# A change to a kernel

A Trainium2 kernel in raw Bass. Each change is traced through the code before it is run; then its result is given, and at the end why.

## The kernel

This version passes the check below. Parts that the changes do not touch are left out, as marked.

~~~python
from contextlib import ExitStack
import concourse.bass as bass
from concourse import mybir
ALU = mybir.AluOpType
ACT = mybir.ActivationFunctionType
AX_X = mybir.AxisListType.X
F32 = mybir.dt.float32
BF16 = mybir.dt.bfloat16
I32 = mybir.dt.int32
I16 = mybir.dt.int16
U8 = mybir.dt.uint8
P = 128
W_K = 12.0
EPS = 1e-12
LAYERS = 2
def ge(eng, sem, value):
    if isinstance(value, int) and value <= 0:
        return
    eng.wait_ge(sem, value)
def recommender_program(nc, items, inputs, alias, features, adj_row, adj_col, adj_val, emb,
                        w_1, w_2, glu1_w, glu1_b, glu2_w, out):
    B, L = items.shape
    N, D = emb.shape
    E = adj_row.shape[0]
    BT = B // P
    BUCKET = 256
    NB = -(-N // BUCKET)
    ROWS = NB * BUCKET
    COLS = E // P
    TAIL = E - COLS * P
    C = 8
    CA = 6
    SG = 8
    GR = -(-(COLS + 1) // (C * SG))
    R = 4
    NK = -(-(SG * C * P + NB * (R - 1)) // (R * P))
    LC = NK * R
    GC = SG * C
    H = GC // 2
    SKIP = NK // 2 + 1
    RANK = 19
    BIG = float(2 ** 23)
    KEPT = 7
    LAST = -(-(COLS + 1 - (GR - 1) * GC) // C)
    NKL = -(-(LAST * C * P + NB * (R - 1)) // (R * P)) // 2 * 2 + 1
    LCL = NKL * R
    SKIPL = NKL // 2 + 1
    FIRST = (LC - LCL) // (2 * R)
    Q = 4
    ECOLS = (GR * SG + Q) * C
    assert GR % 2 == 1 and C == 8 and NB == 49 and 1 < LAST < SG and SG % Q == 0
    assert SG * C * P + NB * (R - 1) + SKIP * R <= (P - 1) * LC and LC == 2 * (SKIP * R - 2)
    assert LAST * C * P + NB * (R - 1) + SKIPL * R <= (P - 1) * LCL and LCL == 2 * (SKIPL * R - 2)
    assert (LC - LCL) % (2 * R) == 0 and NKL < NK
    T = 24
    GT = -(-(E + GR * NB * (R - 1)) // P)
    NT = -(-GT // T) * T
    GST = NT // T
    NU = GT + NB - 1
    NP = -(-NU // T) * T
    NST = NP // T
    FAR = float(2 ** 20)
    APART = 5
    assert N + FAR + N < 2 ** 24 and (ROWS + P) <= 2 * L * D and P * NP + P < 2 ** 22
    SR, PR, LEAD = 8, 6, 6
    LINE = 4 * D
    HALF, AT_ONCE = P // 2, 32
    NOWN = GST - 2
    M = 4
    NU = -(-NU // M) * M
    PER = NU // M
    RING = 4 * T
    BEHIND = RING - (NB - 1)
    GRP4 = 4
    NGRP = -(-GT // GRP4)
    KEEP = NOWN // 4
    RW = 2 * L * D + D
    LATE, LATE_END = 4, 2
    assert T % M == 0 and NP - T < NU <= NP and NT - T < GT <= NT - GRP4 and BEHIND > (LATE + 4) * GRP4 and NOWN == GST - 2
    def passes_of(c):
        return min(T, NU - T * c) if isinstance(c, int) else T
    OPEN, NORMS = 5, 8
    assert NST // 2 - 1 == L // 2 and HALF % AT_ONCE == 0 and NST % 2 == 0 and NOWN % 4 == 0 and GST >= 8 and NST == NOWN + 4
    assert NT <= N and NST % 2 == 0 and SG % Q == 0 and D == P and 0 < TAIL < P and T % SR == 0 and T % PR == 0 and LEAD <= PR < SR
    LOOP = 2 * min(NST // 2 - 1, L // 2, NB // 2)
    LG = 4
    NG = -(-L // LG)
    NR = 4
    NS = -(-N // 512)
    REM = N - (NS - 1) * 512
    assert 2 * NG >= NS
    PC = [NP // 3 * n for n in range(4)]
    HELD = "a column is held between 0 and N - 1, and an unused slot's is its tile's number, below NT <= N; a line has 512 bytes"
    FITS = "a tile's offset is 256 times the buckets that begin at or before it, less one: 0 to ROWS - 256"
    def is_own(j):
        return j % T == T - 1 and 1 <= j // T <= NOWN
    def landed_of(layer, gi):
        c, q = divmod(gi, T // GRP4)
        whole = [16 * sum(1 for k in range(GST) for j in range(T * k + GRP4 * q, min(T * k + GRP4 * q + GRP4, GT)) if not is_own(j))]
        return layer * whole[0] + 16 * sum(1 for k in range(c + 1) for j in range(T * k + GRP4 * q, min(T * k + GRP4 * q + GRP4, GT))
                                           if not is_own(j))
    assert T % 4 == 0 and NP % 3 == 0 and NP // 3 <= 512 and NP - P * (NP // P) > 0 and P + NB - 1 <= 2 * P
    HERE = "a pass's tile has its rows in one of RING slots: 0 to RING - 1, times D"
    with ExitStack() as ctx:
        def sb(name, shape, dt=F32):
            return ctx.enter_context(nc.sbuf_tensor(name, shape, dt))
        def sem(name):
            return ctx.enter_context(nc.semaphore(name))
        slots = nc.dram_tensor("sorted_edges", [NT * P // R, 2 * R], F32).ap()
        table1 = nc.dram_tensor("table1", [ROWS, D], F32).ap()
        combined = nc.dram_tensor("combined", [ROWS + P * APART, D], F32).ap()
        acc = sb("acc", [P, ROWS])
        big = sb("big", [P, ROWS])
# ... lines 114 to 116 left out
        def carve(base, words, dt=F32):
            v = base[:, at[0]:at[0] + words]
            at[0] += words
            return v if dt == F32 else v.bitcast(dt)
        e_row = carve(big, ECOLS, I32)
        e_col = carve(big, ECOLS, I32)
# ... lines 123 to 128 left out
        at_c = big[:, 0:Q * C * 2 * LC].rearrange("p (h t w n) -> p h t w n", h=Q, t=C, w=2)
        assert Q * C * 2 * LC <= 4 * ECOLS
        pays = big[:, pay:pay + 2 * ECOLS].rearrange("p (w e) -> p e w", w=2)
        block_at = carve(big, NK * P)
        iota_c = carve(big, LC * C // 2, BF16).rearrange("p (c t) -> p c t", t=C)
        hot_c = carve(big, Q * LC * C // 2, BF16).rearrange("p (h c t) -> p h c t", h=Q, t=C)
# ... lines 135 to 273 left out
        bank = [ctx.enter_context(nc.psum_tensor(f"bank{i}", [P, 512], F32)) for i in range(8)]
        row_p = bank[0][:, 0:P]
        row_c = bank[1][:, 0:LC]
        def in_bank(bt, k, q):
            return bank[q + (2 * (k % 2) if bt == 0 else 0)]
        def octv(b):
            return bank[b][:, 0:NB * C].rearrange("p (b t) -> p b t", t=C)
        def group_bank(g):
            return bank[4 + 2 * (g % 2)]
# ... lines 283 to 287 left out
        s_blank = sem("s_blank")
        s_row = sem("s_row")
        s_lat = sem("s_lat")
        s_gate = sem("s_gate")
        s_init = sem("s_init")
        s_zero = sem("s_zero")
        s_v = sem("s_v")
        s_oh1 = sem("s_oh1")
        s_h = sem("s_h")
        s_red = sem("s_red")
        s_ls = sem("s_ls")
        s_lc = sem("s_lc")
        s_lcc = sem("s_lcc")
        s_tge = sem("s_tge")
        s_map = sem("s_map")
        s_mapv = sem("s_mapv")
        s_slot = sem("s_slot")
        s_low = sem("s_low")
        s_chk = sem("s_chk")
        s_pv = sem("s_pv")
        s_oh = sem("s_oh")
        s_pre = sem("s_pre")
        s_rk = sem("s_rk")
        s_hc = sem("s_hc")
        s_hp = sem("s_hp")
        s_val = sem("s_val")
        s_valv = sem("s_valv")
        s_pm = sem("s_pm")
        s_bg = sem("s_bg")
        s_dst = sem("s_dst")
        s_to = sem("s_to")
        s_gev = sem("s_gev")
        s_sct = sem("s_sct")
        s_free = sem("s_free")
        s_mtr = sem("s_mtr")
        s_mtc = sem("s_mtc")
        s_mta = sem("s_mta")
        s_meta = sem("s_meta")
        s_meta0 = sem("s_meta0")
        s_mr = sem("s_mr")
        s_mrdy = sem("s_mrdy")
        s_lines = sem("s_lines")
        s_line = [sem(f"s_line{h}") for h in range(4)]
        s_g = [sem(f"s_g{q}") for q in range(T // GRP4)]
        s_gd = sem("s_gd")
        s_S = [sem(f"s_S{m}") for m in range(M)]
        s_mm = [sem(f"s_mm{m}") for m in range(M)]
        s_acc = [sem(f"s_acc{m}") for m in range(M)]
        s_t1w = sem("s_t1w")
        s_eld = sem("s_eld")
        s_fld = sem("s_fld")
        s_fz = sem("s_fz")
        s_ea = sem("s_ea")
        s_ssq = sem("s_ssq")
        s_cmb = sem("s_cmb")
# ... lines 343 to 383 left out
        GRP = 7
        assert NB % GRP == 0
        FULL, LEFT = N // BUCKET, N % BUCKET
# ... lines 387 to 395 left out
        def _(sp):
# ... lines 397 to 416 left out
            def own_rows(source, first, h):
                for a in range(0, HALF, AT_ONCE):
                    _, starts = nc.values_load_multi_w_load_instructions(
                        own_at[2 * h:2 * h + 1, bass.ds(first + a, AT_ONCE)], engines=[mybir.EngineType.SP],
                        min_val=0, max_val=LINE * (N - 1), skip_runtime_bounds_check_because=HELD)
                    for p, begin in enumerate(starts):
                        sp.dma_start(msg_bytes[h][a + p:a + p + 1, :],
                                     source[bass.ds(begin, LINE)].rearrange("(o b) -> o b", o=1)).then_inc(s_line[h], 16)
            def own_tile(layer, source, r, h):
                if not (isinstance(r, int) and r < 4):
                    sp.wait_ge(s_mm[M - 1], r * (T // M) + (PER * layer - T // M))
                own_rows(source, (r - h) * (HALF // 4) - (0 if h else HALF), h)
            def own_tiles(layer, source):
                if layer:
                    sp.wait_ge(s_t1w, 16 * (NB // GRP))
                for r in range(1, 4):
                    own_tile(layer, source, r, r)
                with sp.Fori(1, KEEP) as i:
                    for h in range(4):
                        own_tile(layer, source, 4 * i + h, h)
                own_tile(layer, source, NOWN, 0)
            sp.wait_ge(s_mrdy, 3)
            own_tiles(0, emb_bytes)
            def table_rows(source, landed):
                sp.dma_start(big_rows[:, 0:FULL, :], source[0:FULL * BUCKET, :].rearrange("(b p q) d -> p b (q d)", p=P, q=2)
                             ).then_inc(landed, 16)
                sp.dma_start(big_rows[0:LEFT // 2, FULL, :],
                             source[FULL * BUCKET:N - 1, :].rearrange("(p q) d -> p (q d)", q=2)).then_inc(landed, 16)
                sp.dma_start(big_rows[LEFT // 2:LEFT // 2 + 1, FULL, 0:D], source[N - 1:N, :]).then_inc(landed, 16)
# ... lines 446 to 458 left out
            sp.wait_ge(s_copy, 2)
            sp.dma_start(copies, ring[:, ROWS:ROWS + D].unsqueeze(1).broadcast_to([P, APART, D])).then_inc(s_cw, 16)
            for bt in range(BT):
                for q in range(-(-NS // 2)):
# ... lines 463 to 472 left out
        def _(pool):
            pool.iota(iota_bc[:, :, :], [[1, NB], [0, GC]], base=0, channel_multiplier=0,
                      allow_small_or_imprecise_dtypes=True).then_inc(s_cst, 1)
            pool.memset(onesb[:, :], 1.0).then_inc(s_cst, 1)
            pool.memset(ones[:, :], 1.0).then_inc(s_cst, 1)
# ... lines 478 to 483 left out
            pool.memset(gate[:, :], 0.0).then_inc(s_gate, 1)
            pool.iota(slot_iota[:, :], [[P, NP]], base=0, channel_multiplier=1,
                      allow_small_or_imprecise_dtypes=True).then_inc(s_cst, 1)
            pool.iota(iota_p[:, :], [[1, P]], base=0, channel_multiplier=0,
                      allow_small_or_imprecise_dtypes=True).then_inc(s_cst, 1)
            pool.iota(iota_c[:, :, :], [[1, LC], [0, C]], base=-(LC // 2), channel_multiplier=0,
                      allow_small_or_imprecise_dtypes=True).then_inc(s_cst, 1)
            pool.iota(block_at[:, :], [[R, NK], [LC, P]], base=-SKIP * R, channel_multiplier=0,
                      allow_small_or_imprecise_dtypes=True).then_inc(s_cst, 1)
            pool.iota(block_id[:, :], [[1, NK]], base=-SKIP, channel_multiplier=NK,
                      allow_small_or_imprecise_dtypes=True).then_inc(s_cst, 1)
            pool.iota(iota_r[:, :].rearrange("p (q n) -> p q n", q=2), [[1, 2], [2, P]], base=0, channel_multiplier=0,
                      allow_small_or_imprecise_dtypes=True).then_inc(s_cst, 1)
            pool.iota(iota_l[:, :], [[1, L]], base=0, channel_multiplier=0,
                      allow_small_or_imprecise_dtypes=True).then_inc(s_cst, 1)
            pool.iota(copy_at[:, :], [[0, 1]], base=ROWS, channel_multiplier=APART,
                      allow_small_or_imprecise_dtypes=True).then_inc(s_cst, 1)
            pool.wait_ge(s_cst, 12)
            pool.memset(block_id[0:1, 0:SKIP], FAR).then_inc(s_cst, 1)
            pool.iota(blank[:, :, 0:1], [[BUCKET, NT], [0, 1]], base=0, channel_multiplier=0,
                      allow_small_or_imprecise_dtypes=True).then_inc(s_blank, 1)
            pool.memset(blank[:, :, 1:2], 0.0).then_inc(s_blank, 1)
            def opened(n, waits):
                pool.wait_ge(s_gate, n + 1)
                for s, v in waits:
                    ge(pool, s, v)
                pool.tensor_tensor(gate[:, 0:1], gate[:, 1:2], gate[:, 1:2], ALU.add).then_inc(s_gate, 1)
            def scatter(g, h, blocks=NK, skip=0):
                opened(g, [(s_gev, g + 3), (s_to, g + 2)])
                for k in range(blocks):
                    pool.indirect_dma_start(slots, bass.IndirectOffsetOnAxis(block_to[:, h, k:k + 1], 0),
                                            moved[:, h, (skip + k) * R:(skip + k + 1) * R, :].rearrange("p r w -> p (r w)"), None,
                                            bounds_check=NT * P // R - 1, oob_is_err=False).then_inc(s_sct, 16)
                pool.wait_ge(s_free, g + 3)
                pool.wait_ge(s_sct, 16 * (NK * g + blocks))
                pool.tensor_tensor(gate[:, 2:3], gate[:, 1:2], gate[:, 1:2], ALU.add).then_inc(s_free, 1)
            pool.wait_ge(s_ls, 1)
            pool.iota(block_at_l[:, :], [[R, NKL], [LCL, P]], base=-SKIPL * R, channel_multiplier=0,
                      allow_small_or_imprecise_dtypes=True).then_inc(s_lat, 1)
            pool.iota(block_id_l[:, :], [[1, NKL]], base=-SKIPL, channel_multiplier=NKL,
                      allow_small_or_imprecise_dtypes=True).then_inc(s_lat, 1)
            pool.wait_ge(s_lat, 2)
            pool.memset(block_id_l[0:1, 0:SKIPL], FAR).then_inc(s_lat, 1)
            pool.sem_inc(s_free, 3)
            pool.wait_ge(s_zero, 16)
            with pool.Fori(0, GR // 2) as i:
                for h in range(2):
                    scatter(2 * i + h, h)
            scatter(GR - 1, 0, NKL, FIRST)
            def group_landed(layer, gi):
                c, q = divmod(gi, T // GRP4)
                pool.wait_ge(s_g[q], landed_of(layer, gi))
                if is_own(T * c + GRP4 * q + GRP4 - 1):
                    pool.wait_ge(s_line[c % 4], 16 * P)
                    pool.sem_clear(s_line[c % 4])
                pool.sem_inc(s_gd, 1)
            def known(gi):
                return max(0, gi + 1 - (LATE if gi < NGRP - LATE else LATE_END))
            def gather_group(layer, source, gi):
                for past in range(known(gi - 1), known(gi)):
                    group_landed(layer, past)
                if gi % 2 == 0 and GRP4 * gi >= RING:
                    pool.wait_ge(s_mm[M - 1], PER * layer + (GRP4 * gi + 2 * GRP4 - BEHIND) // M)
                for j in range(GRP4 * gi, min(GRP4 * gi + GRP4, GT)):
                    if is_own(j):
                        continue
                    pool.indirect_dma_start(msg[:, j % RING, :], None, source,
                                            bass.IndirectOffsetOnAxis(m_col[:, j:j + 1], 0)).then_inc(s_g[gi % (T // GRP4)], 16)
            for layer, source in enumerate((emb, table1)):
                pool.wait_ge(s_mrdy, 1)
                if layer:
                    pool.wait_ge(s_t1w, 16 * (NB // GRP))
                for gi in range(NGRP):
                    if layer == 0 and gi == T // GRP4:
                        pool.wait_ge(s_mrdy, 3)
# ... lines 559 to 563 left out
            for bt in range(BT):
                half = bt % 2
                for l in range(L):
                    if l % LG == 0:
                        k = l // LG
                        if bt == 0:
                            ge(pool, s_gnT, min(NB, NORMS * (k - OPEN)))
                        else:
                            ge(pool, s_x, NG * bt + k - OPEN)
                        if bt >= 2:
                            pool.wait_ge(s_wd, L * (bt - 2) + min(L, LG * (k + 1)))
                    pool.indirect_dma_start(seq[:, half, l, :], None, combined,
                                            bass.IndirectOffsetOnAxis(sidi[:, l, bt:bt + 1], 0)
                                            ).then_inc(s_sq[half * NG + l // LG], 16)
        @block.scalar
        def _(act):
# ... lines 580 to 596 left out
            act.wait_ge(s_lcc, 1)
            act.activation(bank[6][:, 0:2 * LC], ones[:, 0:1].broadcast_to([P, 2 * LC]), ACT.Copy, scale=0.0).then_inc(s_az, 1)
            act.activation(bank[7][:, 0:NK], ones[:, 0:1].broadcast_to([P, NK]), ACT.Copy, scale=0.0).then_inc(s_az, 1)
            def evacuate(g, h):
                act.wait_ge(s_free, g + 2)
                act.copy(moved[:, h, :, :].rearrange("p c w -> p w c"),
                         group_bank(h)[:, 0:2 * LC].rearrange("p (w c) -> p w c", w=2)).then_inc(s_gev, 1)
            def payloads(g, s, h):
                n, r = SG * g + s, s % Q
                act.wait_ge(s_hc, n + 1)
                act.wait_ge(s_pm, n + 1)
                act.copy(idle[:, r:r + 1], ones[:, 0:1])
                for t in range(CA):
                    if s == 1 and t == C // 4:
                        act.wait_ge(s_pm, SG * g + Q)
                        evacuate(g - 1, 1 - h)
                    for q, what in enumerate((code, e_val)):
# ... lines 614 to 620 left out
            for s in range(LAST):
                payloads(GR - 1, s, 0)
            act.wait_ge(s_pm, SG * (GR - 1) + LAST + Q)
            evacuate(GR - 1, 0)
            def fetch(layer, c, h):
                ge(act, s_mm[M - 1], PER * layer + (T // M * (c - 1) if not isinstance(c, int) or c else -(passes_of(NST - 1) // M)))
                act.copy(mlo[:, h * T:(h + 1) * T], m_lo[:, bass.ds(c * T, T)])
                act.copy(mval[:, h * T:(h + 1) * T], m_val[:, bass.ds(c * T, T)]).then_inc(s_mr, 1)
            act.wait_ge(s_to, GR + 1)
            act.activation(acc[:, :], ones[:, 0:1].broadcast_to([P, ROWS]), ACT.Copy, scale=0.0).then_inc(s_az, 1)
            act.copy(bank[7][:, 0:BUCKET], iota_r[:, :]).then_inc(s_row, 1)
            for m in range(-(-NP // P)):
# ... lines 633 to 642 left out
            def own_rows(source, first, h):
                for a in range(0, HALF, AT_ONCE):
                    _, starts = nc.values_load_multi_w_load_instructions(
                        own_at[2 * h + 1:2 * h + 2, bass.ds(first + a, AT_ONCE)], engines=[mybir.EngineType.Activation],
                        min_val=0, max_val=LINE * (N - 1), skip_runtime_bounds_check_because=HELD)
                    for p, begin in enumerate(starts):
                        act.dma_start(msg_bytes[h][HALF + a + p:HALF + a + p + 1, :],
                                      source[bass.ds(begin, LINE)].rearrange("(o b) -> o b", o=1)).then_inc(s_line[h], 16)
            def round_rows(layer, source, r, k):
                fetch(layer, r, k % 2)
                own_rows(source, (r - k) * (HALF // 4) - (0 if k else HALF), k)
            def layer_rounds(layer, source):
                own_rows(source, 0, 1)
                for r in range(2, 4):
                    round_rows(layer, source, r, r)
                with act.Fori(1, KEEP) as i:
                    for k in range(4):
                        round_rows(layer, source, 4 * i + k, k)
                round_rows(layer, source, NOWN, 0)
                for c in range(NOWN + 1, NST):
                    fetch(layer, c, c % 2)
# ... lines 664 to 687 left out
            def tanh_step(bt, k):
                m, w = NG * bt + k, min(LG, L - LG * k)
                act.wait_ge(s_z, m + 1)
                ge(act, s_y, NG * (bt - 1) + k + 1)
                for j in range(w):
                    l = LG * k + j
                    last = act.activation(nh1[:, l * P:(l + 1) * P], in_bank(bt, k, 1)[:, j * P:(j + 1) * P],
                                          ACT.Tanh, bias=posb[:, L - 1 - l:L - l])
                last.then_inc(s_th, 1)
            def read_in(bt, k):
                if bt >= BT:
                    return
                m, w = NG * bt + k, min(LG, L - LG * k)
                if k < NG:
                    act.wait_ge(s_x, m + 1)
                    ge(act, s_z, m - 1)
                    act.copy(xT[:, m % 2, 0:w * P], in_bank(bt, k, 0)[:, 0:w * P]).then_inc(s_xc, 1)
                if k:
                    tanh_step(bt, k - 1)
            for k in range(NG + 1):
                read_in(0, k)
            for w in range(BT + 1):
                for k in range(NG):
# ... lines 711 to 716 left out
                    if w and 2 * k < NS:
                        m = (-(-NS // 2)) * (w - 1) + k
                        n = 512 if 2 * k < NS - 1 else REM
                        act.wait_ge(s_sc, NS * (w - 1) + 2 * k + 1)
                        ge(act, s_out[m % 4], 16 * (m // 4))
                        act.copy(ostage[:, m % 4, 0:n], bank[5][:, 0:n]).then_inc(s_sca, 1)
                read_in(w + 1, NG)
# ... lines 724 to 727 left out
        def _(dve):
# ... lines 729 to 735 left out
            def link(ins):
                chain[0] += 1
                ins.then_inc(s_v, 1)
                dve.wait_ge(s_v, chain[0])
# ... lines 740 to 744 left out
            def hot_buckets(g):
                dve.tensor_tensor(hot_b[:, :, :], iota_bc[:, :, :],
                                  bkt[:, bass.ds(g * GC, GC)].unsqueeze(1).broadcast_to([P, NB, GC]),
                                  ALU.is_equal).then_inc(s_oh, 1)
            def count_group(g):
                dve.tensor_tensor(kept[:, g, :, :] if g < KEPT else tally[:, g % 2, :, :], iota_bc[:, :, :],
                                  bkt[:, g * GC:(g + 1) * GC].unsqueeze(1).broadcast_to([P, NB, GC]),
                                  ALU.is_equal).then_inc(s_oh1, 1)
            count_group(0)
# ... lines 754 to 765 left out
            for g in range(GR):
                last = dve.tensor_tensor_scan(gcum[:, g, :], ones[:, 0:NB], gpad[:, g, :], 0.0, ALU.mult, ALU.add)
            link(last)
            dve.tensor_copy(lstart[:, 0:GR, NB:NB + 1], gcum[:, :, NB - 1:NB])
            link(dve.tensor_tensor(lstart[:, 0:GR, 0:NB], gcum[:, :, :], gpad[:, :, :], ALU.subtract))
            link(dve.tensor_reduce(tot[:, :], gpad[:, :, :].rearrange("p g b -> p b g"), AX_X, ALU.add))
            link(dve.tensor_tensor_scan(cum[:, :], ones[:, 0:NB], tot[:, :], 0.0, ALU.mult, ALU.add))
            link(dve.tensor_tensor(start[:, :], cum[:, :], tot[:, :], ALU.subtract))
            dve.wait_ge(s_zero, 16)
            link(dve.tensor_copy(gofs[:, 0, :], start[:, :]))
            for g in range(1, GR):
                link(dve.tensor_tensor(gofs[:, g, :], gofs[:, g - 1, :], gpad[:, g - 1, :], ALU.add))
            dve.memset(delta[:, :, NB:NB + 1], FAR)
            link(dve.tensor_tensor(delta[:, :, 0:NB], gofs[:, :, :], lstart[:, 0:GR, 0:NB], ALU.subtract))
            link(dve.tensor_scalar(delta[:, :, :], delta[:, :, :], 1.0 / R, None, ALU.mult))
            dve.tensor_copy(dstep[:, :, 0:1], delta[:, :, 0:1])
            dve.tensor_tensor(dstep[:, :, 1:NB + 1], delta[:, :, 1:NB + 1], delta[:, :, 0:NB], ALU.subtract).then_inc(s_ls, 1)
            link(dve.tensor_single_scalar(bkt_i, e_row, BUCKET - 1, ALU.bitwise_and))
            link(dve.tensor_scalar(col_f, e_col, 0.0, float(N - 1), ALU.max, ALU.min))
            link(dve.scalar_tensor_tensor(code, col_f, float(BUCKET), bkt_i, ALU.mult, ALU.add))
            link(dve.scalar_tensor_tensor(code, bkt, 0.0, code, ALU.is_ge, ALU.mult))
            dve.wait_ge(s_lc, 1)
            dve.tensor_copy(lscol[:, :], bank[5][0:NB + 1, 0:GR])
            dve.tensor_copy(dscol[:, :], bank[5][0:NB + 1, GR:2 * GR]).then_inc(s_lcc, 1)
            def hot_columns(g, s, h):
                n, r = SG * g + s, s % Q
                dve.wait_ge(s_val, CA * n + CA)
                dve.tensor_tensor(hot_c[:, r, :, :], row_c.unsqueeze(2).broadcast_to([P, LC, C]),
                                  place_c[:, h, s * C:(s + 1) * C].unsqueeze(1).broadcast_to([P, LC, C]),
                                  ALU.is_equal).then_inc(s_hc, 1)
            def hot_partitions(g, s, h):
                n, r = SG * g + s, s % Q
                dve.wait_ge(s_pm, n + 1)
                dve.tensor_tensor(at_p[:, r, :, :], row_p.unsqueeze(1).broadcast_to([P, C, P]),
                                  place_p[:, h, s * C:(s + 1) * C].unsqueeze(2).broadcast_to([P, C, P]),
                                  ALU.is_equal).then_inc(s_hp, 1)
            def last_columns(g, s):
                n, r = SG * g + s, s % Q
                dve.wait_ge(s_hc, n + 1)
                dve.tensor_tensor(at_c[:, r, CA:C, :, :],
                                  hot_c[:, r, :, CA:C].rearrange("p n t -> p t n").unsqueeze(2).broadcast_to([P, C - CA, 2, LC]),
                                  pays[:, bass.ds(n * C + CA, C - CA), :].unsqueeze(3).broadcast_to([P, C - CA, 2, LC]),
                                  ALU.mult).then_inc(s_valv, 1)
            def edges_before(g):
                dve.wait_ge(s_pre, g + 1)
                dve.tensor_reduce(ahead[:, :], octv(5), AX_X, ALU.add).then_inc(s_rk, 1)
            def first_places(g):
                dve.wait_ge(s_rk, RANK * g + 1)
                dve.scalar_tensor_tensor(first[:, :], ahead[:, :], 1.0,
                                         lstart[:, bass.ds(g, 1), 0:NB].rearrange("p o b -> p (o b)"),
                                         ALU.add, ALU.add).then_inc(s_rk, 1)
            def first_rounded(g):
                dve.wait_ge(s_rk, RANK * g + 2)
                dve.tensor_scalar(round_1[:, :], first[:, :], 1.0 / P, BIG, ALU.mult, ALU.add).then_inc(s_rk, 1)
            def first_high(g):
                dve.wait_ge(s_rk, RANK * g + 3)
                dve.tensor_scalar(pairs[:, :, 0:1], round_1[:, :].unsqueeze(2), BIG, None, ALU.subtract).then_inc(s_rk, 1)
            def first_low(g):
                dve.wait_ge(s_rk, RANK * g + 4)
                dve.scalar_tensor_tensor(pairs[:, :, 1:2], pairs[:, :, 0:1], -float(P), first[:, :].unsqueeze(2),
                                         ALU.mult, ALU.add).then_inc(s_rk, 1)
            def pair_counts(g, hot):
                dve.tensor_tensor(pairs[:, :, 2:H + 2], hot[:, :, 0:H], hot[:, :, H:GC], ALU.add).then_inc(s_rk, 1)
            def lane_scan(g):
                dve.wait_ge(s_rk, RANK * g + 6)
                dve.tensor_tensor_scan(summed[:, :, :].rearrange("p b t -> p (b t)"),
                                       carry[:, :, :].rearrange("p b t -> p (b t)"),
                                       pairs[:, :, :].rearrange("p b t -> p (b t)"), 0.0, ALU.mult, ALU.add
                                       ).then_inc(s_rk, 1)
            def second_of_pair(g, hot):
                dve.wait_ge(s_rk, RANK * g + 7)
                dve.tensor_tensor(lane[:, :, H:GC], summed[:, :, 2:H + 2], hot[:, :, H:GC], ALU.mult).then_inc(s_rk, 1)
            def first_of_pair(g, hot):
                dve.tensor_tensor(lane[:, :, 0:H], summed[:, :, 2:H + 2], hot[:, :, H:GC], ALU.subtract).then_inc(s_rk, 1)
            def own_bucket(g, hot):
                dve.wait_ge(s_rk, RANK * g + 9)
                dve.tensor_tensor(lane[:, :, 0:H], lane[:, :, 0:H], hot[:, :, 0:H], ALU.mult).then_inc(s_rk, 1)
            def fold(g, step):
                rows = (49, 25, 13, 7, 4, 2, 1)
                half, skip = rows[step] // 2, rows[step + 1]
                dve.wait_ge(s_rk, RANK * g + 10 + step)
                if skip > 1:
                    last = dve.tensor_tensor(lane[:, 0:half, :], lane[:, 0:half, :],
                                             lane[:, skip:skip + half, :], ALU.add)
                else:
                    last = dve.tensor_tensor(posf[:, :], lane[:, 0, :], lane[:, 1, :], ALU.add)
                last.then_inc(s_rk, 1)
            def place_rounded(g, width):
                dve.wait_ge(s_rk, RANK * g + 16)
                dve.tensor_scalar(round_2[:, :], posf[:, :], (1.0 / width) * (1.0 + 2.0 ** -16), BIG, ALU.mult, ALU.add
                                  ).then_inc(s_rk, 1)
            def place_partition(g, h):
                dve.wait_ge(s_rk, RANK * g + 17)
                dve.tensor_scalar(place_p[:, h, :], round_2[:, :], BIG, None, ALU.subtract).then_inc(s_rk, 1)
            def place_column(g, h, width):
                dve.wait_ge(s_rk, RANK * g + 18)
                dve.scalar_tensor_tensor(place_c[:, h, :], place_p[:, h, :], -float(width), posf[:, :],
                                         ALU.mult, ALU.add).then_inc(s_rk, 1)
            def begun_buckets(g, grid, blocks):
                dve.tensor_copy(dsnow[:, :], dscol[:, bass.ds(g, 1)])
                dve.tensor_scalar(begun[0:NB + 1, 0:blocks * P], grid[0:NB + 1, :], lscol[:, bass.ds(g, 1)], None,
                                  ALU.is_ge).then_inc(s_bg, 1)
            def targets(g, h, number, blocks):
                dve.wait_ge(s_dst, g + 2)
                dve.wait_ge(s_free, g + 2)
                dve.tensor_tensor(block_to[:, h, 0:blocks], bank[7][:, 0:blocks], number[:, :], ALU.add).then_inc(s_to, 1)
            def sort_group(g, h, width=LC, hot=hot_b):
                for s in range(SG):
                    if s == 0 and hot is hot_b:
                        hot_buckets(g + 1)
                    elif s == 3:
                        edges_before(g + 1)
                    elif s == 4:
                        first_high(g + 1)
                    elif s == 5:
                        second_of_pair(g + 1, hot)
                        first_of_pair(g + 1, hot)
                        own_bucket(g + 1, hot)
                    elif s == 6:
                        fold(g + 1, 2)
                    elif s == 7:
                        fold(g + 1, 5)
                    if s == 0:
                        dve.wait_ge(s_rk, RANK * g + RANK)
                    hot_columns(g, s, h)
                    hot_partitions(g, s, h)
                    if s == 3:
                        first_places(g + 1)
                    elif s == 4:
                        first_low(g + 1)
                    elif s == 5:
                        fold(g + 1, 0)
                    elif s == 6:
                        fold(g + 1, 3)
                    elif s == 7:
                        place_rounded(g + 1, width)
                    last_columns(g, s)
                    if s == 1:
                        targets(g - 1, 1 - h, block_id, NK)
                    elif s == 2:
                        begun_buckets(g, block_at, NK)
                    elif s == 3:
                        first_rounded(g + 1)
                    elif s == 4:
                        pair_counts(g + 1, hot)
                        lane_scan(g + 1)
                    elif s == 5:
                        fold(g + 1, 1)
                    elif s == 6:
                        fold(g + 1, 4)
                    elif s == 7:
                        place_partition(g + 1, 1 - h)
                        place_column(g + 1, 1 - h, width)
            dve.wait_ge(s_lcc, 1)
            dve.tensor_copy(row_c, iota_c[:, :, 0]).then_inc(s_row, 1)
            dve.wait_ge(s_row, 2)
            dve.sem_inc(s_val, Q * CA)
            edges_before(0)
            first_places(0)
            first_rounded(0)
            first_high(0)
            first_low(0)
            pair_counts(0, kept[:, 0])
            lane_scan(0)
# ... lines 930 to 932 left out
            for step in range(6):
                fold(0, step)
            place_rounded(0, LC)
            place_partition(0, 0)
            place_column(0, 0, LC)
            for g in range(KEPT - 1):
                sort_group(g, g % 2, LC, kept[:, g + 1])
            with dve.Fori(KEPT // 2, GR // 2 - 1) as i:
                for h in range(2):
                    sort_group(2 * i + h, h)
# ... lines 943 to 946 left out
            for s in range(LAST):
                hot_columns(GR - 1, s, 0)
                hot_partitions(GR - 1, s, 0)
                last_columns(GR - 1, s)
                if s == 0:
                    targets(GR - 2, 1, block_id, NK)
                    begun_buckets(GR - 1, block_at_l, NKL)
            targets(GR - 1, 0, block_id_l, NKL)
# ... lines 955 to 981 left out
            dve.tensor_scalar(tile_ge, slot_iota[0:NB, :], coef[0:NB, 3:4], None, ALU.is_ge).then_inc(s_tge, 1)
            dve.wait_ge(s_pm, SG * (GR - 1) + LAST + Q)
            for n in range(3):
                a, b = PC[n], PC[n + 1]
# ... lines 986 to 1008 left out
            def low_rows(a, b, w):
                rows = sorted_rows[0:w, a:b, :, 0]
                link(dve.tensor_copy(low_i[0:w, a:b, :], rows))
                link(dve.tensor_single_scalar(low_i[0:w, a:b, :], low_i[0:w, a:b, :], BUCKET - 1, ALU.bitwise_and))
                return dve.tensor_copy(rows, low_i[0:w, a:b, :])
            def code_columns(m):
                w = min(P, NT - P * m)
                dve.wait_ge(s_mtr, m + 1)
                return dve.tensor_copy(m_code[:, m * P:m * P + w], bank[m % 2][:, 0:w])
            def valid_weights(m):
                w = min(P, NP - P * m)
                dve.wait_ge(s_chk, m + 1)
                dve.tensor_tensor(m_val[:, m * P:m * P + w], bank[5 + m % 2][:, 0:w], m_val[:, m * P:m * P + w],
                                  ALU.mult).then_inc(s_pv, 1)
# ... lines 1023 to 1057 left out
            def one_hot(layer, it, u):
                if u % T == 0:
                    dve.wait_ge(s_mr, it * 2 + (NST * layer + u // T + 1))
                dve.tensor_scalar(onehot[:, u % SR, :], bank[7][:, 0:BUCKET], mlo[:, u:u + 1], mval[:, u:u + 1],
                                  ALU.is_equal, ALU.mult).then_inc(s_S[u % M], 1)
# ... lines 1063 to 1076 left out
            def session_rows(l, v):
                dve.wait_ge(s_v, v + l)
                for bt in range(BT):
                    last = dve.scalar_tensor_tensor(junkl[:, bt, :], iota_l[:, :], al_f[:, bt, bass.ds(l, 1)],
                                                    it_n[:, bt, :], ALU.is_equal, ALU.mult,
                                                    accum_out=sidf[:, bass.ds(l, 1), bt])
                last.then_inc(s_v, 1)
            def add_embeddings(c):
                dve.wait_ge(s_acc[M - 1], PER + T // M * (c + 1) + 1)
                dve.tensor_tensor(acc[:, bass.ds(2 * D * c, 2 * D)], acc[:, bass.ds(2 * D * c, 2 * D)],
                                  big[:, bass.ds(2 * D * c, 2 * D)], ALU.add).then_inc(s_ea, 1)
            def turns(layer, it, n):
                return it * (2 * T // M) + (PER * layer + n)
            def round_step(layer, c, it, h, last=False):
                _, offs = nc.values_load_multi_w_load_instructions(
                    tile_off[:, bass.ds(c * T, T)], engines=[mybir.EngineType.DVE],
                    min_val=0, max_val=ROWS - BUCKET, skip_runtime_bounds_check_because=FITS)
                for u in range(passes_of(c)):
# ... lines 1095 to 1097 left out
                    if layer and u == 0:
                        dve.wait_ge(s_ea, c + 2 if not isinstance(c, int) else min(c, NB) + 2)
                    dve.wait_ge(s_acc[before], turns(layer, it, (s - 1) // M + 1 + (before == M - 1)))
                    add = dve.tensor_tensor(acc[:, bass.ds(off, BUCKET)], acc[:, bass.ds(off, BUCKET)],
# ... lines 1102 to 1206 left out
            for w in range(BT + 1):
# ... lines 1208 to 1213 left out
                for k in range(NG):
                    if w < BT:
                        m, n = NG * w + k, min(LG, L - LG * k)
                        dve.wait_ge(s_y, m + 1)
                        ge(dve, s_sg, m - 1)
                        dve.tensor_tensor(ysum[:, m % 2, 0:n * P].rearrange("p (l n) -> p l n", n=P),
                                          bank[2 + m % 2][:, 0:n * P].rearrange("p (l n) -> p l n", n=P),
                                          bias2[:, :].unsqueeze(1).broadcast_to([P, n, P]), ALU.add).then_inc(s_ya, 1)
                    if w and k == 0:
                        dve.wait_ge(s_sT, w)
# ... lines 1224 to 1227 left out
                    if w and 2 * k + 1 < NS:
                        m = (-(-NS // 2)) * (w - 1) + k
                        dve.wait_ge(s_sc, NS * (w - 1) + 2 * k + 2)
                        ge(dve, s_out[m % 4], 16 * (m // 4))
                        dve.tensor_copy(ostage[:, m % 4, 512:1024], bank[6][:, :]).then_inc(s_scv, 1)
                if w < BT:
# ... lines 1234 to 1246 left out
        def _(pe):
# ... lines 1248 to 1252 left out
            pe.wait_ge(s_wTc, 3)
            pe.matmul(bank[6][:, 0:L], w1a[:, :], eT[:, :], start=True, stop=True).then_inc(s_pos, 1)
            pe.wait_ge(s_posc, 1)
            for g in range(GR):
                pe.wait_ge(s_oh1, g + 1)
                for s in range(SG):
                    last = pe.matmul(group_bank(g)[:, 0:NB * C], onesb[:, :],
                                     (kept[:, g, :, :] if g < KEPT else tally[:, g % 2, :, :])[:, :, s * C:(s + 1) * C],
                                     start=(s == 0), stop=(s == SG - 1))
                last.then_inc(s_h, 1)
            pe.wait_ge(s_ls, 1)
            for g in range(GR):
                pe.matmul(bank[5][0:NB + 1, g:g + 1], lstart[0:1, g, :], ones[0:1, 0:1], start=True, stop=True)
                last = pe.matmul(bank[5][0:NB + 1, GR + g:GR + g + 1], dstep[0:1, g, :], ones[0:1, 0:1],
                                 start=True, stop=True)
            last.then_inc(s_lc, 1)
            pe.wait_ge(s_lcc, 1)
            def edges_before(g, hot):
                if hot is hot_b:
                    pe.wait_ge(s_oh, g - KEPT + 1)
                for s in range(SG):
                    last = pe.matmul(octv(5), lower[:, :], hot[:, :, s * C:(s + 1) * C],
                                     start=(s == 0), stop=(s == SG - 1))
                last.then_inc(s_pre, 1)
            def permute(g, s, h, steps):
                n, r = SG * g + s, s % Q
                if s == 0:
                    pe.wait_ge(s_gev, g + 1)
                pe.wait_ge(s_hp, n + 1)
                for t in range(C):
                    if t < CA:
                        pe.wait_ge(s_val, Q * CA + CA * n + t + 1)
                    elif t == CA:
                        pe.wait_ge(s_valv, n + 1)
                    last = pe.matmul(group_bank(h)[:, 0:2 * LC], at_p[:, r, t, :],
                                     at_c[:, r, t, :, :].rearrange("p w c -> p (w c)"),
                                     start=(s == 0 and t == 0), stop=(s == steps - 1 and t == C - 1))
                last.then_inc(s_pm, 1)
            def bucket_steps(g, blocks=NK):
                pe.wait_ge(s_bg, g + 1)
                for k in range(blocks):
                    last = pe.matmul(bank[7][:, k:k + 1], begun[0:NB + 1, k * P:(k + 1) * P], dsnow[:, :],
                                     start=True, stop=True)
                last.then_inc(s_dst, 1)
            pe.wait_ge(s_az, 2)
            pe.sem_inc(s_dst, 1)
            pe.sem_inc(s_gev, 1)
            pe.sem_inc(s_pm, Q)
            edges_before(0, kept[:, 0])
            def sort_group(g, h, hot):
                for s in range(SG):
                    permute(g, s, h, SG)
                    if s == 0:
                        edges_before(g + 1, hot)
                    elif s == 4:
                        bucket_steps(g)
            for g in range(KEPT - 1):
                sort_group(g, g % 2, kept[:, g + 1])
            with pe.Fori(KEPT // 2, GR // 2) as i:
                for h in range(2):
                    sort_group(2 * i + h, h, hot_b)
# ... lines 1314 to 1319 left out
            for k in range(4):
                for n in range(3):
# ... lines 1322 to 1324 left out
                    if k < 3:
                        ins = pe.matmul(bank[(n, (3, 5, 6)[n])[k % 2]][:, 0:b - a], coef[0:NB, k:k + 1].broadcast_to([NB, P]),
                                        tile_ge[:, a:b], start=True, stop=True)
                    else:
                        ins = pe.matmul(bank[(3, 5, 6)[n]][0:1, 0:b - a], ones[0:NB, 0:1], tile_ge[:, a:b], start=True, stop=True)
                    ins.then_inc(s_map, 1)
            def turned(m):
                w = min(P, NT - P * m)
                ge(pe, s_mtc, m - 1)
                pe.transpose(bank[m % 2][:, 0:w], sorted_rows[0:w, m, :, 0], ident[0:w, 0:w]).then_inc(s_mtr, 1)
            def pass_chunk(m):
                w = min(P, NP - P * m)
                h = min(P, NT - P * m)
                ge(pe, s_mta, m - 1)
                ge(pe, s_pv, m - 1)
                for q in range(2):
                    last = pe.matmul(bank[2 + m % 2 + 3 * q][:, 0:w], sorted_rows[0:h, m, :, q], pick[0:h, m, 0:w],
                                     start=True, stop=(m == 0))
                    if m:
                        last = pe.matmul(bank[2 + m % 2 + 3 * q][:, 0:w], sorted_rows[:, m - 1, :, q], pick[:, m - 1, P:P + w],
                                         start=False, stop=True)
                last.then_inc(s_chk, 1)
            pe.wait_ge(s_mapv, 9)
# ... lines 1348 to 1360 left out
            def products(layer, c, it, h):
                n = passes_of(c)
                _, offs = nc.values_load_multi_w_load_instructions(
                    slot_off[:, bass.ds(c * T, T)], engines=[mybir.EngineType.PE],
                    min_val=0, max_val=(RING - 1) * D, skip_runtime_bounds_check_because=HERE)
                _, need = nc.values_load_multi_w_load_instructions(
# ... lines 1367 to 1386 left out
            pe.matmul(bank[4][:, 3 * P:3 * P + D], ident[:, row:row + 1].broadcast_to([P, P]),
                      ring[:, 2 * D * FULL + side * D:2 * D * FULL + (side + 1) * D], start=True, stop=True).then_inc(s_copy, 1)
            for g in range(NB):
                pe.wait_ge(s_gn, g + 1)
# ... lines 1391 to 1394 left out
            def first_product(bt, k):
                m, w = NG * bt + k, min(LG, L - LG * k)
                pe.wait_ge(s_xc, m + 1)
                ge(pe, s_th, m if bt else m - 1)
                pe.matmul(in_bank(bt, k, 1)[:, 0:w * P], w1b[:, :], xT[:, m % 2, 0:w * P], start=True, stop=True).then_inc(s_z, 1)
            def rows_in(bt, k):
                if bt >= BT:
                    return
                m, w = NG * bt + k, min(LG, L - LG * k)
                pe.wait_ge(s_sq[bt % 2 * NG + k], 16 * w * (bt // 2 + 1))
                ge(pe, s_xc, m if bt else m - 1)
                for j in range(w):
                    last = pe.transpose(in_bank(bt, k, 0)[:, j * P:(j + 1) * P], seq[:, bt % 2, LG * k + j, :], ident[:, :])
                last.then_inc(s_x, 1)
            def read_out(bt, k):
                m, w = NG * bt + k, min(LG, L - LG * k)
                pe.wait_ge(s_sg, m + 1)
                ge(pe, s_bm, m - 1)
                for j in range(w):
                    last = pe.matmul(bank[(4, 7)[m % 2]][:, j:j + 1], nh2[:, m % 2, j * P:(j + 1) * P], w2c[:, :],
                                     start=True, stop=True)
                last.then_inc(s_bt, 1)
            def scores(bt, n):
                if bt < 0 or n >= NS:
                    return
                w = 512 if n < NS - 1 else REM
                if n % 2:
                    ge(pe, s_scv, (NS // 2) * bt + n // 2)
                else:
                    ge(pe, s_sca, (-(-NS // 2)) * bt + n // 2)
                pe.matmul(bank[5 + n % 2][:, 0:w], selT[:, :], acc[:, 512 * n:512 * n + w],
                          start=True, stop=True).then_inc(s_sc, 1)
            for k in range(NG):
                rows_in(0, k)
# ... lines 1429 to 1431 left out
            for w in range(BT + 1):
                if w < BT:
# ... lines 1434 to 1436 left out
                    pe.wait_ge(s_hsc, w + 1)
                    pe.matmul(bank[7][:, P:2 * P], g2T[:, :], hsT[:, :], start=True, stop=True).then_inc(s_p2, 1)
                for k in range(NG):
                    if w < BT:
# ... lines 1441 to 1449 left out
                        pe.matmul(bank[2 + m % 2][:, 0:n], g1T[:, :], nh1[:, k * LG * P:k * LG * P + n],
                                  start=True, stop=True).then_inc(s_y, 1)
                    rows_in(w + 1, k)
                    if w and k == 0:
# ... lines 1454 to 1465 left out
_INS = ["r_items", "r_inputs", "r_alias_inputs", "L0_rec_item_features", "L0_rec_adj_row", "L0_rec_adj_col",
        "L0_rec_adj_val", "L0_rec_emb", "L0_rec_w_1", "L0_rec_w_2", "L0_rec_glu1_w", "L0_rec_glu1_b", "L0_rec_glu2_w"]
def kernel(**inputs):
# ... lines 1469 to 1474 left out
    for name in _INS:
        a = _np.ascontiguousarray(inputs[name])
        arrays[f"in_{name}"] = a
        args.append(nc.dram_tensor(f"in_{name}", a.shape, _mybir.dt.from_np(a.dtype), kind="ExternalInput").ap())
    shape = (inputs["r_items"].shape[0], inputs["L0_rec_emb"].shape[0])
    args.append(nc.dram_tensor("scores", shape, _mybir.dt.float32, kind="ExternalOutput").ap())
# ... lines 1481 to 1484 left out
~~~

## The check

Each version is built for the chip and then run in the instruction-level simulator with its race detector on. The run must end, and the outputs must be finite and agree with the reference within bounds. A version can fail by a data race, a semaphore race, a deadlock, NaN or inf, wrong values, a read of memory that it has not written, or a refusal by the build. The simulator fills memory that was never written with NaN and refuses most reads of bytes that still belong to an earlier tile.

## Change 1, to the kernel above

~~~diff
--- before.py
+++ after.py
@@ -47,6 +47,8 @@
     SKIPL = NKL // 2 + 1
     FIRST = (LC - LCL) // (2 * R)
     Q = 4
+    LENT = {5: 3, 11: 5}
+    LENT_STEPS = (3, 5, SG - 1)
     ECOLS = (GR * SG + Q) * C
     assert GR % 2 == 1 and C == 8 and NB == 49 and 1 < LAST < SG and SG % Q == 0
     assert SG * C * P + NB * (R - 1) + SKIP * R <= (P - 1) * LC and LC == 2 * (SKIP * R - 2)
@@ -312,6 +314,7 @@
         s_hp = sem("s_hp")
         s_val = sem("s_val")
         s_valv = sem("s_valv")
+        s_valg = sem("s_valg")
         s_pm = sem("s_pm")
         s_bg = sem("s_bg")
         s_dst = sem("s_dst")
@@ -508,12 +511,24 @@
                 for s, v in waits:
                     ge(pool, s, v)
                 pool.tensor_tensor(gate[:, 0:1], gate[:, 1:2], gate[:, 1:2], ALU.add).then_inc(s_gate, 1)
-            def scatter(g, h, blocks=NK, skip=0):
+            def last_columns(g, s):
+                n, r = SG * g + s, s % Q
+                pool.wait_ge(s_hc, n + 1)
+                pool.wait_ge(s_pm, n + 1)
+                pool.tensor_tensor(at_c[:, r, CA:C, :, :],
+                                   hot_c[:, r, :, CA:C].rearrange("p n t -> p t n").unsqueeze(2).broadcast_to([P, C - CA, 2, LC]),
+                                   pays[:, bass.ds(n * C + CA, C - CA), :].unsqueeze(3).broadcast_to([P, C - CA, 2, LC]),
+                                   ALU.mult).then_inc(s_valg, 1)
+            def scatter(g, h, blocks=NK, skip=0, lent=False):
                 opened(g, [(s_gev, g + 3), (s_to, g + 2)])
                 for k in range(blocks):
+                    if lent and k in LENT:
+                        last_columns(g + 1, LENT[k])
                     pool.indirect_dma_start(slots, bass.IndirectOffsetOnAxis(block_to[:, h, k:k + 1], 0),
                                             moved[:, h, (skip + k) * R:(skip + k + 1) * R, :].rearrange("p r w -> p (r w)"), None,
                                             bounds_check=NT * P // R - 1, oob_is_err=False).then_inc(s_sct, 16)
+                if lent:
+                    last_columns(g + 1, SG - 1)
                 pool.wait_ge(s_free, g + 3)
                 pool.wait_ge(s_sct, 16 * (NK * g + blocks))
                 pool.tensor_tensor(gate[:, 2:3], gate[:, 1:2], gate[:, 1:2], ALU.add).then_inc(s_free, 1)
@@ -526,9 +541,11 @@
             pool.memset(block_id_l[0:1, 0:SKIPL], FAR).then_inc(s_lat, 1)
             pool.sem_inc(s_free, 3)
             pool.wait_ge(s_zero, 16)
-            with pool.Fori(0, GR // 2) as i:
+            with pool.Fori(0, GR // 2 - 1) as i:
                 for h in range(2):
-                    scatter(2 * i + h, h)
+                    scatter(2 * i + h, h, lent=True)
+            scatter(GR - 3, 0, lent=True)
+            scatter(GR - 2, 1)
             scatter(GR - 1, 0, NKL, FIRST)
             def group_landed(layer, gi):
                 c, q = divmod(gi, T // GRP4)
@@ -790,6 +807,10 @@
             def hot_columns(g, s, h):
                 n, r = SG * g + s, s % Q
                 dve.wait_ge(s_val, CA * n + CA)
+                if s < Q and s + Q in LENT_STEPS:
+                    ge(dve, s_valg, len(LENT_STEPS) * g + (LENT_STEPS.index(s + Q) + 1 - 2 * len(LENT_STEPS)))
+                elif s >= Q and s - Q in LENT_STEPS:
+                    ge(dve, s_valg, len(LENT_STEPS) * g + (LENT_STEPS.index(s - Q) + 1 - len(LENT_STEPS)))
                 dve.tensor_tensor(hot_c[:, r, :, :], row_c.unsqueeze(2).broadcast_to([P, LC, C]),
                                   place_c[:, h, s * C:(s + 1) * C].unsqueeze(1).broadcast_to([P, LC, C]),
                                   ALU.is_equal).then_inc(s_hc, 1)
@@ -899,7 +920,8 @@
                         fold(g + 1, 3)
                     elif s == 7:
                         place_rounded(g + 1, width)
-                    last_columns(g, s)
+                    if s not in LENT_STEPS or (isinstance(g, int) and g == 0):
+                        last_columns(g, s)
                     if s == 1:
                         targets(g - 1, 1 - h, block_id, NK)
                     elif s == 2:
@@ -1283,7 +1305,12 @@
                     if t < CA:
                         pe.wait_ge(s_val, Q * CA + CA * n + t + 1)
                     elif t == CA:
-                        pe.wait_ge(s_valv, n + 1)
+                        if isinstance(g, int) and g == 0:
+                            pe.wait_ge(s_valv, s + 1)
+                        elif s in LENT_STEPS:
+                            pe.wait_ge(s_valg, len(LENT_STEPS) * g + (LENT_STEPS.index(s) + 1 - len(LENT_STEPS)))
+                        else:
+                            pe.wait_ge(s_valv, (SG - len(LENT_STEPS)) * g + (len(LENT_STEPS) + s + 1 - sum(x < s for x in LENT_STEPS)))
                     last = pe.matmul(group_bank(h)[:, 0:2 * LC], at_p[:, r, t, :],
                                      at_c[:, r, t, :, :].rearrange("p w c -> p (w c)"),
                                      start=(s == 0 and t == 0), stop=(s == steps - 1 and t == C - 1))
~~~

### Trace

1. The hunks, in order:
   - New constants `LENT = {5: 3, 11: 5}` and `LENT_STEPS = (3, 5, 7)`, since SG - 1 = 7.
   - A new semaphore `s_valg`.
   - Pool gains `last_columns`: it reads `hot_c` and `pays`, writes `at_c[:, r, CA:C]`, and increments `s_valg`. `scatter` gains `lent`.
   - Pool's loop becomes Fori(0, GR // 2 - 1), then GR-3 (lent), GR-2 (not lent), GR-1.
   - DVE `hot_columns` gains waits on `s_valg`.
   - DVE `sort_group` skips `last_columns` at steps 3, 5 and 7, except in group 0.
   - PE `permute` picks between `s_valv` and `s_valg` at t == CA.

2. Sizes. L and E are not printed. `(ROWS + P) <= 2 * L * D` with ROWS = 12544 and D = 128 gives L >= 50. With L = 50, `NST // 2 - 1 == L // 2` gives NST = 52, so NOWN = 48, GST = 50 and NT = 1200. Then GT lies in 1177..1196, so E + 147·GR lies in about 150529..153088. GR = 19 is the odd value that fits: E is at most 150295, COLS at most 1174, and the last group has at most 1175 - 1152 = 23 columns, so LAST <= 3. NK = ceil(8339/512) = 17 and LC = 68, which agrees with `LC == 2 * (SKIP * R - 2)` at SKIP = 9. Both LENT keys, 5 and 11, are below 17.

3. Are the groups covered once each? Pool's Fori(0, 8) runs scatter 0..15, then 16 lent, 17 plain and 18 plain. Lent scatters 0..16 serve groups 1..17. DVE skips in `sort_group` for g >= 1, and `sort_group` serves groups up to 17 (16 and 17 sit in the left-out lines 943-946; four lines hold calls). Group 0 is whole on DVE. Group 18 has its own loop calling `last_columns(GR - 1, s)`. Scatters 0..18 each run once, so `s_free` and `s_sct` keep their counts. Coverage is exact.

4. Can PE in group 18 wait for a lent step that Pool never does? `s in LENT_STEPS` would ask for `s_valg` >= 3·18 + 1 - 3 = 52 at s = 3, while Pool's total is 3·17 = 51. That would hang, but it needs LAST >= 4. Step 2 gives LAST <= 3 for L = 50, so s is 0, 1, 2 only. A much larger L would alter this; L = 50 is the smallest value that meets the assertion, and L itself is not printed.

5. The `s_valv` counts. DVE makes 8 in group 0 and 5 in each of groups 1 to 17.
   - g = 1, s = 0: PE waits 5 + 3 + 1 = 9; the ninth increment is (1, 0).
   - g = 1, s = 4: 5 + 3 + 5 - 1 = 12; the order is 0, 1, 2, 4, giving 9, 10, 11, 12.
   - g = 1, s = 6: 5 + 3 + 7 - 2 = 13. This matches.
   - g = 6, s = 0: 34; DVE has 8 + 25 before it, so 34.
   - g = 18, s = 2: 90 + 3 + 3 = 96; DVE has 8 + 85 + 3 = 96.

   In group 0, PE waits s + 1 with 8 increments. The constants hold.

6. The `s_valg` counts. Group G, index i reaches 3(G - 1) + i + 1. PE waits 3g + i + 1 - 3, the same number: (1, 3) is 1, (1, 7) is 3, (17, 7) is 51. Only Pool increments this semaphore and nothing printed clears it, so no other increment can meet a wait.

7. `hot_c` slot reuse. Can DVE overwrite a slot Pool still reads? Slot n + 4 replaces n.
   - Step 1 replaces (g-1, 5), whose count is 3(g-2) + 2 = 3g - 4; the code waits 3g + (2 - 6) = 3g - 4.
   - Step 3 replaces (g-1, 7): 3g - 3 against 3g + (3 - 6).
   - Step 7 replaces (g, 3): 3g - 2 against 3g + (1 - 3).

   At g = 0 and g = 1 the values that refer to group 0 are at most 0, and `ge` drops them; there the reader was DVE. At g = 1, s = 7 the wait is 1, which is right. In group 18, s = 1 waits 50, which is (17, 5). The loop's smallest register g is 6, so no negative value arises.

8. `at_c` reuse. Pool's `pool.wait_ge(s_pm, n + 1)` with the initial Q = 4 means that permutes up to n - 4 have completed, so the slot is free. For n = 11 it waits 12, so permute 7 is complete, and that permute had itself waited on `s_valv` for DVE's write. When DVE next writes a slot Pool wrote, as slot 1 in (g+1, 1), `hot_partitions` has just waited `s_pm >= n + 1`, and that permute waited on `s_valg`. ACT's payload covers t < CA, which is other bytes. Ordered both ways.

9. Pool's inputs. `hot_c` of step n is covered by `pool.wait_ge(s_hc, n + 1)`, and only `hot_columns` increments `s_hc`. `pays` holds `code`, which DVE writes through `link`, and `e_val`. The wait for `e_val`'s load is left out, but DVE's own `last_columns(0, 0)` reads it earlier, and Pool's first wait is on `s_hc` >= 12, after that DVE program point. The order carries over.

10. Legality. The operands are SBUF only: `at_c`, `hot_c` and `pays` are carved or viewed from `big`. No PSUM is touched, which the Trainium skill's GPSIMD page forbids. The patterns have a partition and three free dimensions, [2, 2, LC], the same as DVE's. The product is 0 or 1 times a value in fp32, so it is exact. Each core reads only its own partitions, so the page's warning about consecutive Pool instructions across cores does not apply.

11. Cycles. Take scatter(g) at group g + 1. It opens on `s_gev` g + 3 (ACT payload (g+1, 1), which needs group g fully permuted) and `s_to` g + 2 (DVE targets at (g+1, 1)).
    - Group g's permutes need lent (g, 7), given by scatter(g-1) before its closing waits. No need for scatter(g).
    - DVE up to (g+1, 1) needs `s_valg` for (g, 5), also scatter(g-1). `targets` waits `s_free >= g + 2`, reached with the initial 3 plus scatter(g-2).
    - Lent (g+1, 3) needs hot_columns(g+1, 3), which waits for (g, 7): already given. It also needs permute (g, 7).
    - Lent (g+1, 5) needs hot_columns(g+1, 5), which has no `s_valg` wait, and permute (g+1, 1), which takes `s_valv`.
    - Lent (g+1, 7) needs hot_columns(g+1, 7), which waits for (g+1, 3), and permute (g+1, 3), which waits for the same. Both precede it on Pool.

    For g = 0, scatter(0) opens at `s_gev` 3 and `s_to` 2, in group 1, before step 3 is due. For g = 16, group 17 is served; scatter(17) then opens in group 18 with no loan. Each dependency points backwards.

12. The closing wait of scatter(g), `s_free >= g + 3`, is met by 3 + g earlier increments. `s_sct` counts as before; the tensor_tensor between DMAs touches neither `moved` nor `block_to`. Late reuse of `big` follows the last permutes, which waited on every lent write.

13. Weighing. Counts, slot reuse and ordering all agree. The riskiest access is Pool's read of `hot_c` slot 3 for (g, 3) while DVE goes on to (g, 7); it is closed by `ge(dve, s_valg, ... - len(LENT_STEPS))` in the `s >= Q` branch. What remains is LAST, derived rather than printed, and the left-out lines of groups GR-3, GR-2 and GR-1. The forecast is a pass.

Verdict before the run: it passes the check (chance of passing: 88 in 100).

### Result

The version passed the check. It also gave the right result on a Trainium2 chip.

## Why change 1 passed

A near version failed with a data race:

~~~text
RaceCondition: Single-core race (core 0)
WRITE(big) without proper synchronization with prior op READ(big) which is Pool instruction #33, but this WRITE is only synchronized with Pool instructions through #25.
Prior Instruction I-3608 :  PL TensorTensor out=[dt.float32@big_set+4080:[[12544, 128], [1, 272]]] in=[dt.bfloat16@big_set+22758:[[25088, 128], [1, 2], [0, 2], [8, 68]], dt.float32@big_set:R[Pool_tmp_3617][[12544, 128], [1, 2], [1248, 2], [0, 68]]] op=AluOpType.mult  update:S[s_valg]++1
[cut]
~~~

From that version to this one:

~~~diff
--- before.py
+++ after.py
@@ -808,4 +808,8 @@
                 n, r = SG * g + s, s % Q
                 dve.wait_ge(s_val, CA * n + CA)
+                if s < Q and s + Q in LENT_STEPS:
+                    ge(dve, s_valg, len(LENT_STEPS) * g + (LENT_STEPS.index(s + Q) + 1 - 2 * len(LENT_STEPS)))
+                elif s >= Q and s - Q in LENT_STEPS:
+                    ge(dve, s_valg, len(LENT_STEPS) * g + (LENT_STEPS.index(s - Q) + 1 - len(LENT_STEPS)))
                 dve.tensor_tensor(hot_c[:, r, :, :], row_c.unsqueeze(2).broadcast_to([P, LC, C]),
                                   place_c[:, h, s * C:(s + 1) * C].unsqueeze(1).broadcast_to([P, LC, C]),
~~~

The change moves one reader of `hot_c` to another engine. Before it, DVE both wrote a `hot_c` slot and read it in its own `last_columns`. Now Pool reads slot 3 or slot 1 for steps 3, 5 and 7, while DVE refills the slot four steps later.

The old wait in `hot_columns`, `dve.wait_ge(s_val, CA * n + CA)`, counts ACT's payloads only. With the initial `Q * CA` it shows that ACT has finished step n - 4. It says nothing of Pool's read of that slot for step n - 4. For the refills at (g, 7) and (g, 1), the wait that would cover Pool indirectly, through PE, is `s_pm` in `hot_partitions`, and that comes after the `hot_columns` write.

The two added `ge(dve, s_valg, ...)` branches close this. The refill at (g, 7) waits 3g - 2, which is lent step (g, 3). Those at (g, 1) and (g, 3) wait 3g - 4 and 3g - 3, which are (g-1, 5) and (g-1, 7).

The near version lacks exactly these branches. Its message names a Pool multiply that updates `s_valg` and reads bf16 data in `big`. The output offset 4080 is 3·1088 + 6·136, so it is slot 3, from step 3 or 7. The part shown does not name the write. The only lines that differ are waits directly before DVE's `hot_columns` write, which is the printed write that refills a `hot_c` slot, so the write is that refill. The rule, that a write must be ordered after another engine's read, comes from the message.

The trace in hindsight. Step 7 decided it: it named the slot reuse and recounted all three waits, and step 13 picked the same access. Recounted: `s_valv` is 96 at (18, 2), and `s_valg` totals 51. Steps 2 and 4 derived GR = 19 and LAST at most 3 from an assumed L = 50. The stride 1248 in the message equals (19·8 + 4)·8 and so confirms GR = 19, and the pass settles the doubt about a wait for 52. Step 3 for groups 16 and 17, step 9 for the load of `e_val`, and step 12 for the late reuse of `big` rest on left-out lines; the run found no fault there.

To carry over. When a read of a rotating buffer moves from the engine that refills it to another engine, check that the refill itself waits for that read, and recount the wait for each slot across the group boundary; a later wait on the same engine does not cover it.
